# A change to a kernel

A Trainium2 kernel in raw Bass. Each change is traced through the code before it is run; then its result is given, and at the end why.

## The inputs

The reference program's inputs, by name, type and shape:

~~~text
x: float32 [64, 256, 257, 2]
L0_tok_sqrt_eig: float32 [1, 256, 257]
L0_tok_pct: float32 [257, 256, 256]
L0_attn_K: float32 [512, 512]
L0_attn_temperature: float32 [1]
L0_attn_bias: float32 [1]
L0_ffn_W: float32 [7, 160, 160]
L0_ffn_b: float32 [7, 160]
~~~

## The kernel

This version passes the check below. Parts that the changes do not touch are left out, as marked.

~~~python
from contextlib import ExitStack
import math
import numpy as np
import concourse.bass as bass
from concourse import mybir
F32 = mybir.dt.float32
F32R = mybir.dt.float32r
U32 = mybir.dt.uint32
BF16 = mybir.dt.bfloat16
ACT = mybir.ActivationFunctionType
ALU = mybir.AluOpType
AX_X = mybir.AxisListType.X
P = 128
NB, NLAT, MMAX, NLON = 64, 256, 257, 512
TILES = NLAT // P
CH = NLON // P
EPS = 1e-5
GM = 4
GROUPS = (MMAX - 1) // GM
RING1 = 8
SETS = 4
PARTS = GM // 2
LEAD = 20
HELD = 12
FROM = P - HELD * GM // 2
ROW = 40
OUT_LO, OUT_W = 128, 32
FAR = 1048576.0
HALF = NLON // 2
Q = NLON // 4
RE_EVEN, IM_EVEN, RE_ODD, IM_ODD = (0, Q + 1), (Q + 1, 2 * Q), (2 * Q, 3 * Q), (3 * Q, 4 * Q)
DFT_COLS = IM_ODD[1]
MID = 5
WCOLS = 2 * P
TJ = 8
MAGIC = 12582912.0
LAYERS = MID + 1
TOK = TJ * P
STEPS = NB * NLAT // TOK
TILES5 = 5
DVE_HI, ACT_HI = (0, 2, 4), (1, 3)
AHEAD = NB - 5
WEIGHTS = NB - 4
HIGHEST = 3.4028235e38
def wait(eng, sem, value):
    if isinstance(value, int) and value <= 0:
        return
    eng.wait_ge(sem, value)
class OnChip:
    def __init__(self, nc, ctx):
        def sb(name, shape, dt=F32):
            return ctx.enter_context(nc.sbuf_tensor(name, shape, dt))
# ... lines 53 to 60 left out
        self.bias = sb("bias", [P, 1])
        self.rows = sb("rows", [P, TILES])
        self.count_i = sb("count_i", [P, 1], U32)
        self.dc = sb("dc", [NB, NLAT])
        self.rec0 = sb("rec0", [P, 8, ROW])
        self.rec_filled = ctx.enter_context(nc.semaphore("rec_filled"))
        self.hold_at = (nc.sbuf_base + 31) // 32 * 32
        self.hold = sb("hold", [P, HELD * GM, NLAT])
    def add_ffn(self, nc, ctx):
        def sb(name, shape, dt=F32):
            return ctx.enter_context(nc.sbuf_tensor(name, shape, dt))
        self.W5 = sb("W5", [P, MID, P + 32])
        self.W7 = sb("W7", [P, P + 32])
        self.fb = sb("fb", [P, 13])
        self.sel = sb("sel", [64, 2])
        self.iota = sb("iota", [P, 16])
        self.Wf = sb("Wf", [P, MID, WCOLS])
        self.W1f = sb("W1f", [64, 4, P])
def stage1_spectrum(nc, const, xs_in, pct_in, se_in, K_in, FT_in, others, spec):
    with ExitStack() as ctx:
        def sb(name, shape, dt=F32):
            return ctx.enter_context(nc.sbuf_tensor(name, shape, dt))
        def sem(name):
            return ctx.enter_context(nc.semaphore(name))
        xg = sb("xg", [P, RING1, GM * 2, P])
        pg = sb("pg", [P, RING1, GM * 2, NLAT])
        cg = sb("cg", [P, SETS, GM * 2, P])
        se = sb("se", [P, MMAX * 2])
        stage = sb("stage", [P, 2, 2 * GM, NLAT])
        hold = const.hold
# ... lines 91 to 94 left out
        bank = [ctx.enter_context(nc.psum_tensor(f"s1b{i}", [P, 2, NLAT], F32)) for i in range(8)]
        se_loaded = sem("se_loaded")
        top_loaded = sem("top_loaded")
        top_scaled = sem("top_scaled")
        top_summed = sem("top_summed")
        top_kept = sem("top_kept")
        loaded = [sem(f"s1_loaded{i}") for i in range(RING1)]
        scaled = sem("s1_scaled")
        summed = sem("s1_summed")
        copied = sem("s1_copied")
        stored = [sem(f"s1_stored{i}") for i in range(2)]
        const_loaded = sem("const_loaded")
        pe_KF = sem("pe_KF")
        act_KF = sem("act_KF")
        pe_G = sem("pe_G")
        act_Ghi = sem("act_Ghi")
        dve_Glo = sem("dve_Glo")
        block = ctx.enter_context(nc.Block())
        KF_AFTER = {3: 0, 5: 1, 7: 2, 9: 3}
        G_AFTER = {11: 0, 13: 1, 15: 2, 17: 3}
        GLO_AFTER = {14: 0, 16: 1, 18: 2, 19: 3}
        def side(c):
            return bank[6 + c % 2][:, :, :].rearrange("p m w -> p (m w)")
        def groups(eng, group):
            for g in range(LEAD):
                group(g, g % RING1)
            with eng.Fori(LEAD, GROUPS - HELD - RING1 + 1, RING1) as g0:
                for u in range(RING1):
                    group(g0 + u, (LEAD + u) % RING1)
            for g in range(GROUPS - HELD, GROUPS):
                group(g, g % RING1)
        @block.sync
        def _(sp):
            def load(g, b):
                sp.dma_start(xg[:, b], xs_in[:, bass.ds(g * GM * 2, GM * 2), :]).then_inc(loaded[b], 16)
                sp.dma_start(pg[:, b], pct_in[:, bass.ds(g * GM * 2, GM * 2), :]).then_inc(loaded[b], 16)
            sp.dma_start(se[:, :], se_in).then_inc(se_loaded, 16)
            sp.dma_start(x_top, xs_in[:, GROUPS * GM * 2:, :]).then_inc(top_loaded, 16)
            sp.dma_start(p_top, pct_in[:, GROUPS * GM * 2:, :]).then_inc(top_loaded, 16)
            for b in range(RING1):
                load(b, b)
                if b == 1:
                    for dst, src in ((Kf, K_in), (FT, FT_in), *others):
                        sp.dma_start(dst, src).then_inc(const_loaded, 16)
            with nc.sync.Fori(RING1, GROUPS - RING1 + 1, RING1) as g0:
                for b in range(RING1):
                    sp.wait_ge(summed, g0 * PARTS + (b - RING1 + 1) * PARTS)
                    load(g0 + b, b)
        @block.vector
        def _(dve):
            def se_view(g):
                v = se[:, bass.ds(g * GM * 2, GM * 2)]
                return v.unsqueeze(2).to_broadcast([P, GM * 2, P])
            def group(g, b):
                if isinstance(g, int):
                    dve.wait_ge(loaded[b], 32 * (g // RING1) + 32)
                else:
                    dve.wait_ge(loaded[b], g * (32 // RING1) + (32 - b * (32 // RING1)))
                wait(dve, summed, (g - SETS + 1) * PARTS)
                nc.vector.tensor_tensor(
                    cg[:, b % SETS], xg[:, b], se_view(g), ALU.mult).then_inc(scaled, 1)
                if isinstance(g, int) and g in GLO_AFTER:
                    c = GLO_AFTER[g]
                    dve.wait_ge(act_Ghi, c + 1)
                    nc.vector.tensor_tensor(const.Glo[:, c], side(c), const.Ghi[:, c].bitcast(F32),
                                            ALU.subtract).then_inc(dve_Glo, 1)
            dve.wait_ge(se_loaded, 16)
            dve.wait_ge(top_loaded, 32)
            nc.vector.tensor_tensor(
                c_top, x_top,
                se[:, GROUPS * GM * 2:].unsqueeze(2).to_broadcast([P, 2, P]), ALU.mult).then_inc(top_scaled, 1)
            nc.vector.memset(const.rec0[:, :, 1:ROW], 0.0).then_inc(const.rec_filled, 1)
            nc.vector.memset(const.rec0[:, :, 0:1], FAR).then_inc(const.rec_filled, 1)
            groups(nc.vector, group)
        @block.tensor
        def _(pe):
            def group(g, b):
                sets = 3 if isinstance(g, int) and g < LEAD else SETS
                at = g % sets if isinstance(g, int) else b % SETS
                pe.wait_ge(scaled, g + 1)
                wait(pe, copied, (g - sets + 1) * PARTS)
                for part in range(PARTS):
                    for m in (2 * part, 2 * part + 1):
                        for h in range(2):
                            last = nc.tensor.matmul(bank[at * PARTS + part][:, m % 2, :],
                                                    cg[:, b % SETS, m * 2 + h, :], pg[:, b, m * 2 + h, :],
                                                    start=(h == 0), stop=(h == 1))
                    last.then_inc(summed, 1)
                if isinstance(g, int) and g in KF_AFTER:
                    c = KF_AFTER[g]
                    if c == 0:
                        pe.wait_ge(const_loaded, 16 * (2 + len(others)))
                        pe.wait_ge(top_kept, 1)
                    wait(pe, act_KF, c - 1)
                    for d in range(CH):
                        last = nc.tensor.matmul(side(c), Kf[:, d, c * P:(c + 1) * P], FT[:, d, :],
                                                start=(d == 0), stop=(d == CH - 1))
                    last.then_inc(pe_KF, 1)
                if isinstance(g, int) and g in G_AFTER:
                    c = G_AFTER[g]
                    pe.wait_ge(act_KF, CH)
                    wait(pe, dve_Glo, c - 1)
                    for e in range(CH):
                        last = nc.tensor.matmul(side(c), KF[:, e, c * P:(c + 1) * P], FT[:, e, :],
                                                start=(e == 0), stop=(e == CH - 1))
                    last.then_inc(pe_G, 1)
                if isinstance(g, int) and g == LEAD - 1:
                    pe.wait_ge(dve_Glo, CH)
                    pe.wait_ge(copied, LEAD * PARTS)
            pe.wait_ge(top_scaled, 1)
            for h in range(2):
                last = nc.tensor.matmul(bank[7][:, 1, :], c_top[:, h, :], p_top[:, h, :],
                                        start=(h == 0), stop=(h == 1))
            last.then_inc(top_summed, 1)
            groups(nc.tensor, group)
        @block.scalar
        def _(act):
            def group(g, b):
                first, lead = isinstance(g, int) and g == 0, isinstance(g, int) and g < LEAD
                held = isinstance(g, int) and g >= GROUPS - HELD
                at = g % 3 if lead else b % SETS
                half, row = (b // 2) % 2, (b % 2) * GM
                act.wait_ge(summed, g * PARTS + 1)
                if b % 2 == 0 and not held:
                    if isinstance(g, int):
                        wait(act, stored[half], 32 * (g // 4))
                    else:
                        act.wait_ge(stored[half], g * 8 - 16 * half)
                for j in range(PARTS):
                    if j > 0:
                        act.wait_ge(summed, g * PARTS + j + 1)
                    if first and j == 0:
                        nc.scalar.copy(const.dc[:, :], bank[0][0:NB, 0, :])
                    if held:
                        to = hold[:, (g - GROUPS + HELD) * GM + 2 * j:(g - GROUPS + HELD) * GM + 2 * j + 2, :]
                    else:
                        to = stage[:, half, row + 2 * j:row + 2 * j + 2, :]
                    nc.scalar.copy(to, bank[at * PARTS + j][:, :, :]).then_inc(copied, 1)
                    if first and j == 0:
                        act.wait_ge(copied, 1)
                        act.wait_ge(top_summed, 1)
                        nc.scalar.copy(stage[0:NB, 0, 0, :], bank[7][0:NB, 1, :]).then_inc(top_kept, 1)
                        act.wait_ge(top_kept, 1)
                if b % 2 == 1 and not held:
                    act.wait_ge(copied, g * PARTS + PARTS)
                    for c in range(2):
                        act.dma_start(spec[:, bass.ds(g * GM + (c * NLAT - GM), 2 * GM), :],
                                      stage[c * NB:(c + 1) * NB, half]).then_inc(stored[half], 16)
                if lead and g in KF_AFTER:
                    c = KF_AFTER[g]
                    act.wait_ge(pe_KF, c + 1)
                    nc.scalar.copy(KF[:, c], side(c)).then_inc(act_KF, 1)
                if lead and g in G_AFTER:
                    c = G_AFTER[g]
                    act.wait_ge(pe_G, c + 1)
                    nc.scalar.copy(const.Ghi[:, c], side(c)).then_inc(act_Ghi, 1)
            groups(nc.scalar, group)
            for half in range(2):
                act.wait_ge(stored[half], 32 * ((GROUPS - HELD) // 4))
def stage2_blocks(nc, const, ffn_consts, spec, recs, rs, out):
    with ExitStack() as ctx:
        def sb(name, shape, dt=F32):
            return ctx.enter_context(nc.sbuf_tensor(name, shape, dt))
        def sem(name):
            return ctx.enter_context(nc.semaphore(name))
# ... lines 260 to 268 left out
        sb("early", [P, 10752])
        def place(name, at, shape, dt=F32):
            return nc.alloc_sbuf_tensor_at(name, shape, dt, offset=at)
        xt = place("xt", early_at, [P, 4, 4, NLAT])
        sphi = place("sphi", early_at + 16384, [P, 2, CH, NLAT], F32R)
        splo = place("splo", early_at + 24576, [P, 2, CH, NLAT], F32R)
# ... lines 275 to 287 left out
        feat = place("feat", held_at + 39424, [P, TJ, 64])
        xin = place("xin", held_at + 41472, [64, TJ * P], F32R)
        y = place("y", held_at + 45568, [P, 512])
        h = sb("h", [P, 4, TILES, NLON])
        hhi = sb("hhi", [P, 2, TILES, NLON], F32R)
        hlo = sb("hlo", [P, 2, TILES, NLON], F32R)
        squares = sb("squares", [P, 2, TILES, NLON])
        keylo = sb("keylo", [P, CH, NLAT], F32R)
        rrow = sb("rrow", [P, 2, NLAT])
        lsc = sb("lsc", [P, TILES, NLAT])
        th = sb("th", [P, TILES, NLAT])
        lg = sb("lg", [P, TILES, NLAT])
        pr = sb("pr", [P, TILES, NLAT])
# ... lines 301 to 334 left out
        ps_dft = [ctx.enter_context(nc.psum_tensor(f"ps_dft{i}", [P, NLON], F32)) for i in range(2)]
        ps_k = [ctx.enter_context(nc.psum_tensor(f"ps_k{i}", [P, NLON], F32)) for i in range(2)]
        ps_av = [ctx.enter_context(nc.psum_tensor(f"ps_av{i}", [P, NLON], F32)) for i in range(2)]
        ps_l = ctx.enter_context(nc.psum_tensor("ps_l", [P, TILES, NLAT], F32))
        ps_pT = ctx.enter_context(nc.psum_tensor("ps_pT", [P, TILES, NLAT], F32))
# ... lines 340 to 344 left out
        consts_set = sem("consts_set")
# ... lines 346 to 349 left out
        dcT_set = sem("dcT_set")
        x_loaded = [sem(f"x_loaded{i}") for i in range(4)]
# ... lines 352 to 360 left out
        act_sphi = sem("act_sphi")
# ... lines 362 to 414 left out
        dve_res = sem("dve_res")
        dve_hot = sem("dve_hot")
        scattered = sem("scattered")
        block = ctx.enter_context(nc.Block())
        FIRST, LAST = -1, NB + 2
        LOOP = (7, NB - 5)
        def settled(eng):
            eng.nop(nofuse=True)
        def slots(eng, slot):
            for i in range(FIRST, LOOP[0]):
                slot(i, i % 4, lambda n: 0 <= n < NB)
            with eng.Fori(LOOP[0], LOOP[1] - 3, 4) as i0:
                for u in range(4):
                    slot(i0 + u, (LOOP[0] + u) % 4, lambda n: True)
            for i in range(LOOP[1], LAST + 1):
                slot(i, i % 4, lambda n: 0 <= n < NB)
        def steps(eng, body, phases=1):
            known = []
            def count_now():
                if not known:
                    eng.wait_ge(count_set, 2)
                    known.append(eng.value_load(const.count_i[0:1, 0:1], min_val=0, max_val=NB * NLAT))
                return known[0]
            body(0, 0, lambda: eng.If(count_now() > TOK))
            count = count_now()
            with eng.Fori(1, STEPS - 1 + phases, phases) as s0:
                for u in range(phases):
                    s = s0 + u
                    with eng.If(count > s * TOK):
                        body(s, (1 + u) % phases, lambda: eng.If(count > (s + 1) * TOK))
        @block.sync
        def _(sp):
            def load(n, k):
                sp.dma_start(xt[:, k].rearrange("p (h q) w -> p h (q w)", h=2),
                             spec[n].rearrange("(h p q) w -> p h (q w)", h=2, q=2)).then_inc(x_loaded[k], 16)
            for n in range(4):
                sp.dma_start(xt[0:FROM, n].rearrange("p (h q) w -> p h (q w)", h=2),
                             spec[n].rearrange("(h p q) w -> p h (q w)", h=2, q=2)[0:FROM]).then_inc(x_loaded[n], 16)
                for c in range(2):
                    sp.dma_start(xt[FROM:P, n, 2 * c:2 * c + 2, :].rearrange("p q w -> p (q w)"),
                                 const.hold[c * NB + n:c * NB + n + 1, :, :].rearrange("o (p q) w -> o p (q w)", q=2)
                                 ).then_inc(x_loaded[n], 16)
            def store_held(j0, j1):
                m0 = NLAT - HELD * GM
                for j in range(j0, j1):
                    for c in range(2):
                        sp.dma_start(spec[4:NB, c * NLAT + m0 + 8 * j:c * NLAT + m0 + 8 * j + 8, :],
                                     const.hold[c * NB + 4:c * NB + NB, 8 * j:8 * j + 8, :]).then_inc(hold_stored, 16)
            def empty_records(q0, q1):
                empty = recs.rearrange("(q p r) w -> q p r w", p=P, r=8)
                for q in range(q0, q1):
                    sp.dma_start(empty[q], const.rec0[:, :, :]).then_inc(rec_emptied, 16)
            store_held(0, 1)
            sp.wait_ge(const.rec_filled, 2)
            def load_records(s, u):
                sp.dma_start(rt[:, u], recs[bass.ds(s * TOK, TOK), :]
                             .rearrange("(p j) w -> p j w", p=P)).then_inc(rec_loaded[u], 16)
            def load_in_range(s, u):
                load_records(nc.s_assert_within(s, 0, STEPS - 1), u)
            def body(s, u, coming):
                with coming():
                    sp.wait_ge(rec_used, s + 1)
                    sp.nop(nofuse=True)
                    load_in_range(s + 1, 1 - u)
            def slot(i, k, has):
                if has(i):
                    sp.wait_ge(pool_rstd1, i + 1)
                    sp.dma_start(rs[i].rearrange("(p t) -> p t", p=P), rstd1[:, k, :]).then_inc(rs_written, 16)
                    wait(sp, dve_scaled, i - 1)
                    sp.wait_ge(rs_written, i * 16 + 16)
                    sp.dma_start(rrow[:, k % 2], rs[i].unsqueeze(0).to_broadcast([P, NLAT])).then_inc(rrow_loaded[k % 2], 16)
                if isinstance(i, int) and 0 <= i < 3:
                    store_held(1 + 2 * i, min(3 + 2 * i, 6))
                if isinstance(i, int) and i == 2:
                    sp.wait_ge(hold_stored, 16 * HELD)
                    for n in range(2):
                        sp.wait_ge(pe_dft, n * 2 + 2)
                        sp.wait_ge(act_sphi, n + 1)
                        sp.wait_ge(dve_splo, n + 1)
                        load(n + 4, n)
                if has(i) and has(i + 4) and not (isinstance(i, int) and i < 2):
                    sp.wait_ge(pe_dft, i * 2 + 2)
                    sp.wait_ge(act_sphi, i + 1)
                    sp.wait_ge(dve_splo, i + 1)
                    load(i + 4, k)
                if isinstance(i, int) and 2 <= i < 7:
                    empty_records((0, 1, 5, 9, 13)[i - 2], (1, 5, 9, 13, 16)[i - 2])
                if isinstance(i, int) and i == LOOP[1]:
                    for dst, src in ffn_consts:
                        sp.dma_start(dst, src).then_inc(ffn_loaded, 16)
                if isinstance(i, int) and i == AHEAD + 3:
                    for r in range(4):
                        sp.wait_ge(rec_sent[r], 32 * ((AHEAD - r + 3) // 4))
                    sp.wait_ge(rec_used, 1)
                    load_records(0, 0)
                if has(i - 2):
                    sp.wait_ge(act_out, (i - 2) * 2 + 2)
                    sp.dma_start(out[i - 2].rearrange("(t p) w -> p t w", p=P),
                                 o[:, k % 2]).then_inc(out_stored[k % 2], 16)
# ... lines 514 to 518 left out
        def _(pe):
            def product3(out_ap, pairs):
                n = len(pairs)
                for j, (whi, wlo, mhi, mlo) in enumerate(pairs):
                    nc.tensor.matmul(out_ap, whi, mhi, start=(j == 0), stop=False)
                    nc.tensor.matmul(out_ap, whi, mlo, start=False, stop=False)
                    last = nc.tensor.matmul(out_ap, wlo, mhi, start=False, stop=(j == n - 1))
                return last
            def keys(i, k):
                pe.wait_ge(act_sphi, i + 1)
                pe.wait_ge(dve_splo, i + 1)
                wait(pe, act_keyhi, i * 2)
                wait(pe, dve_keylo, i * 2)
                for b in range(2):
                    for e in (2 * b, 2 * b + 1):
                        last = product3(ps_k[b][:, (e % 2) * NLAT:(e % 2 + 1) * NLAT],
                                        [(Ghi[:, d, e * P:(e + 1) * P], Glo[:, d, e * P:(e + 1) * P],
                                          sphi[:, k % 2, d, :], splo[:, k % 2, d, :]) for d in range(CH)])
                    last.then_inc(pe_key, 1)
            def probs_T(n):
                pe.wait_ge(act_exp, n * 2 + 2)
                wait(pe, act_pThi, n * 2)
                wait(pe, dve_pTlo, n * 2)
                for t in range(TILES):
                    for s in range(TILES):
                        last = nc.tensor.transpose(ps_pT[:, s, t * P:(t + 1) * P],
                                                   pr[:, t, s * P:(s + 1) * P], ident[:, :])
                last.then_inc(pe_pT, 1)
            def inverse_dft(n, k):
                pe.wait_ge(x_loaded[k], n * 4 + (48 - 4 * k))
                for t in range(TILES):
                    wait(pe, dve_eo, (n - 1) * 4 + 2 * t + 2)
                    for src, cols in ((0, RE_EVEN), (2, IM_EVEN), (1, RE_ODD), (3, IM_ODD)):
                        last = nc.tensor.matmul(ps_dft[t][:, cols[0]:cols[1]], xt[:, k, src, t * P:(t + 1) * P],
                                                dft[:, cols[0]:cols[1]], start=True, stop=True)
                    last.then_inc(pe_dft, 1)
            def rank(n, k):
                pe.wait_ge(pool_mask, n * 4 + 4)
                wait(pe, dve_scaled, n + 3 if not isinstance(n, int) else min(n + 3, NB))
                if isinstance(n, int) and n >= NB - 2:
                    pe.wait_ge(act_pos, n)
                nc.tensor.matmul(ps_l[:, 0, 0:3], trib[:, :], mask3[:, k % 2, :], start=True, stop=False)
                nc.tensor.matmul(ps_l[:, 0, 0:3], ones[:, :], acc3[:, k % 2, :],
                                 start=False, stop=True).then_inc(pe_rank, 1)
            def logits(i, k):
                pe.wait_ge(act_keyhi, i * 2 + 2)
                pe.wait_ge(dve_keylo, i * 2 + 2)
                wait(pe, dve_scaled, i)
                wait(pe, act_pos, i - 2)
                for t in range(TILES):
                    last = product3(ps_l[:, t, :],
                                    [(keyhi[:, e, t * P:(t + 1) * P], keylo[:, e, t * P:(t + 1) * P],
                                      sphi[:, k % 2, e, :], splo[:, k % 2, e, :]) for e in range(CH)])
                last.then_inc(pe_logit, 1)
            def attend(n, k):
                pe.wait_ge(act_pThi, n * 2 + 2)
                pe.wait_ge(dve_pTlo, n * 2 + 2)
                pe.wait_ge(act_hhi, n + 1)
                pe.wait_ge(dve_hlo, n + 1)
                for t in range(TILES):
                    wait(pe, dve_h2, (n - 1) * 2 + t + 1)
                    product3(ps_av[t][:, :],
                             [(pThi[:, s, t * P:(t + 1) * P], pTlo[:, s, t * P:(t + 1) * P],
                               hhi[:, k % 2, s, :], hlo[:, k % 2, s, :]) for s in range(TILES)]).then_inc(pe_av, 1)
            def features_T(s):
                pe.wait_ge(feat_made, s * 5 + 5)
                pe.nop(nofuse=True)
                for j in range(TJ):
                    last = nc.tensor.transpose(ps_x[j // 4][0:64, (j % 4) * P:(j % 4 + 1) * P], feat[:, j, :], ident[:, :])
                last.then_inc(feat_T, 1)
            def first_tile(s, g):
                wait(pe, act_relu, s * (TILES5 * LAYERS) - 4 + g)
                if g < 4:
                    nc.tensor.matmul(ps_main[g][:, :], W1[:, g // 2, :], xin[:, (g % 2) * 512:(g % 2 + 1) * 512],
                                     start=True, stop=True).then_inc(pe_layer, 1)
                else:
                    for a in range(2):
                        last = nc.tensor.matmul(ps_main[4][:, :], W1[:, 2 + a, :], xin[:, a * 512:(a + 1) * 512],
                                                start=(a == 0), stop=(a == 1))
                    last.then_inc(pe_layer, 1)
            def first_layer(s):
                pe.wait_ge(xin_made, s * 2 + 2)
                for g in range(TILES5):
                    first_tile(s, g)
            def layer(s, L, after0=None, after1=None, between=None):
                w, src = L - 1, (L - 1) % 2
                def product(out_ap, cols, g, start, stop):
                    nc.tensor.matmul(out_ap, Whi[:, w, cols], act_hi[:, src, g], start=start, stop=False)
                    nc.tensor.matmul(out_ap, Whi[:, w, cols], act_lo[:, src, g], start=False, stop=False)
                    return nc.tensor.matmul(out_ap, Wlo[:, w, cols], act_hi[:, src, g], start=False, stop=stop)
                def split_ready(g):
                    pe.wait_ge(dve_lo, s * (TILES5 * MID) + (TILES5 * w + g + 1))
                def main(g, start):
                    split_ready(g)
                    return product(ps_main[g][:, :], slice(0, P), g, start, not start)
                def main_from_rest(g, stop):
                    at = slice(32 * g, 32 * g + 32)
                    return nc.tensor.matmul(ps_main[g][:, :], W5[at, w, 0:P], act_f[at, src, 4],
                                            start=not stop, stop=stop)
                def rest_from_main(g):
                    nc.tensor.matmul(ps_main[4][32 * g:32 * g + 32, :], W5[:, w, P:P + 32], act_f[:, src, g],
                                     start=True, stop=False)
                main(0, True)
                if after0 is not None:
                    after0()
                main(1, True)
                if after1 is not None:
                    after1()
                pe.wait_ge(act_relu, s * (TILES5 * LAYERS) + TILES5 * L)
                for g in range(2):
                    main_from_rest(g, True).then_inc(pe_layer, 1)
                for g in range(2, 4):
                    main_from_rest(g, False)
                for g in range(2, 4):
                    main(g, False).then_inc(pe_layer, 1)
                if between is not None:
                    between()
                for g in range(4):
                    rest_from_main(g)
                split_ready(4)
                product(ps_main[4][:, :], slice(P, 2 * P), 4, False, True).then_inc(pe_layer, 1)
            def last_layer(s):
                src = (LAYERS - 1) % 2
                pe.wait_ge(act_relu, s * (TILES5 * LAYERS) + TILES5 * LAYERS)
                for g in range(4):
                    nc.tensor.matmul(ps_y[32 * g:32 * g + 32, :], W7[:, 0:32], act_f[:, src, g],
                                     start=True, stop=False)
                nc.tensor.matmul(ps_y[:, :], W7[:, 32:32 + P], act_f[:, src, 4],
                                 start=False, stop=True).then_inc(pe_y, 1)
            def results_T(s):
                pe.wait_ge(act_y, s + 1)
                for c in range(4):
                    last = nc.tensor.matmul(ps_x[0][:, c * 4:c * 4 + 4], y[:, c * P:(c + 1) * P], ident[:, 0:P:32],
                                            start=True, stop=True)
                last.then_inc(pe_yT, 1)
            def body(s, u, coming):
                opening = isinstance(s, int)
# ... lines 656 to 668 left out
            def after_first():
                pe.wait_ge(dve_h2, 2 * NB - 1)
                first_tile(0, 3)
            def after_second():
                pe.wait_ge(dve_h2, 2 * NB)
                first_tile(0, 4)
            def slot(i, k, has):
                ending = isinstance(i, int) and i >= NB
                if has(i):
                    keys(i, k)
                if has(i - 1):
                    probs_T(i - 1)
                if has(i - 3) and not (ending and i > NB):
                    rank(i - 3, (k + 1) % 4)
                if ending and i == NB:
                    pe.wait_ge(xin_made, 2)
                    pe.wait_ge(dve_eo, 4 * NB)
                    first_tile(0, 0)
                    first_tile(0, 1)
                if has(i + 1):
                    inverse_dft(i + 1, (k + 1) % 4)
                if has(i):
                    logits(i, k)
                if isinstance(i, int) and i == NB - 1:
                    pe.wait_ge(ffn_loaded, 16 * len(ffn_consts))
                    pe.wait_ge(weight_lo, 4)
                    features_T(0)
                if has(i - 1):
                    attend(i - 1, (k + 3) % 4)
                if ending and i == NB + 1:
                    first_tile(0, 2)
                    layer(0, 1, after_first, after_second, lambda: rank(NB - 2, (NB - 2) % 4))
            pe.wait_ge(consts_set, 5)
            for t in range(TILES):
                last = nc.tensor.transpose(ps_l[:, t, 0:NB], const.dc[:, t * P:(t + 1) * P], ident[0:NB, 0:NB])
            last.then_inc(pe_dcT, 1)
            pe.wait_ge(dcT_set, 1)
            slots(nc.tensor, slot)
            steps(nc.tensor, body)
        @block.scalar
        def _(act):
            def round_half(a):
                nc.scalar.copy(xin[:, a * 512:(a + 1) * 512], ps_x[a][0:64, :]).then_inc(xin_made, 1)
            def round_in(s):
                act.wait_ge(feat_T, s + 1)
                for a in range(2):
                    round_half(a)
            def relu(s, L, tiles=range(TILES5)):
                for g in tiles:
                    act.wait_ge(pe_layer, s * (TILES5 * LAYERS) + (TILES5 * L + g + 1))
                    col = (L if g < 4 else 6 + L)
                    nc.scalar.activation(act_f[:, L % 2, g], ps_main[g][:, :], ACT.Relu,
                                         bias=fb[:, col:col + 1]).then_inc(act_relu, 1)
                    if L < LAYERS - 1 and g in ACT_HI:
                        nc.scalar.activation(act_hi[:, L % 2, g], ps_main[g][:, :], ACT.Relu,
                                             bias=fb[:, col:col + 1]).then_inc(act_hi_made, 1)
            def copy_y(s):
                act.wait_ge(pe_y, s + 1)
                nc.scalar.copy(y[:, :], ps_y[:, :]).then_inc(act_y, 1)
            def body(s, u, coming):
                for L in range(2, LAYERS - 1):
# ... lines 730 to 741 left out
            def squares2(n, r2):
                wait(act, pool_rstd2, n - 1)
                wait(act, act_var2, n * 2)
                for t in range(TILES):
                    act.wait_ge(dve_h2, n * 2 + t + 1)
                    nc.scalar.activation(squares[:, 1, t], h2[:, r2, t], ACT.Square, scale=1.0 / math.sqrt(NLON),
                                         accum_out=var2[:, r2, t:t + 1]).then_inc(act_var2, 1)
            def places(n, r2=None):
                r2 = n % 2 if r2 is None else r2
                act.wait_ge(pe_rank, n + 1)
                wait(act, pool_idx, (n - 1) * 3)
                nc.scalar.copy(pos[:, r2, :], ps_l[:, 0, 0:3]).then_inc(act_pos, 1)
# ... lines 754 to 764 left out
            def slot(i, k, has):
                ending = isinstance(i, int) and i >= NB
                if isinstance(i, int) and i == WEIGHTS:
                    act.wait_ge(ffn_loaded, 16 * len(ffn_consts))
                    act.wait_ge(hold_stored, 16 * HELD)
                    nc.scalar.copy(W1h[:, :, :], const.W1f[:, :, :]).then_inc(weight_hi, 1)
                    nc.scalar.copy(Whi[:, :, :], const.Wf[:, :, :]).then_inc(weight_hi, 1)
                if has(i - 1):
                    n, r2 = i - 1, (k + 1) % 2
# ... lines 774 to 783 left out
                if has(i):
                    act.wait_ge(pe_key, i * 2 + 1)
                    wait(act, pe_logit, i)
                    nc.scalar.copy(keyhi[:, 0:2, :].rearrange("p e w -> p (e w)"), ps_k[0][:, :]).then_inc(act_keyhi, 1)
                if has(i + 1):
                    n, k1 = i + 1, (k + 1) % 4
                    act.wait_ge(x_loaded[k1], n * 4 + (48 - 4 * k1))
                    wait(act, pe_logit, n - 1)
                    nc.scalar.copy(sphi[:, k1 % 2], xt[:, k1]).then_inc(act_sphi, 1)
                if has(i):
                    act.wait_ge(pe_key, i * 2 + 2)
                    nc.scalar.copy(keyhi[:, 2:4, :].rearrange("p e w -> p (e w)"), ps_k[1][:, :]).then_inc(act_keyhi, 1)
                if has(i - 1):
                    n = i - 1
                    act.wait_ge(pe_pT, n + 1)
# ... lines 799 to 808 left out
                if has(i + 1):
                    n = i + 1
                    for t in range(TILES):
                        act.wait_ge(pe_dft, n * 2 + t + 1)
                        wait(act, dve_eo, (n - 1) * 4 + 2 * t + 2)
                        nc.scalar.copy(od[:, t, :], ps_dft[t][:, HALF:NLON]).then_inc(act_od, 1)
                if has(i):
                    act.wait_ge(dve_h, i * 3 + 3)
                    wait(act, pe_av, (i - 1) * 2)
                    nc.scalar.copy(hhi[:, k % 2], h[:, k]).then_inc(act_hhi, 1)
                if ending and i == NB + 1:
                    relu(0, 0, range(2, TILES5))
# ... lines 821 to 847 left out
        def _(dve):
# ... lines 849 to 864 left out
            def split_tile(s, L, g):
                if g in DVE_HI:
                    dve.wait_ge(act_relu, s * (TILES5 * LAYERS) + (TILES5 * L + g + 1))
                    nc.vector.tensor_copy(act_hi[:, L % 2, g], act_f[:, L % 2, g]).then_inc(dve_hi, 1)
                    dve.wait_ge(dve_hi, s * (len(DVE_HI) * MID) + (len(DVE_HI) * L + DVE_HI.index(g) + 1))
                else:
                    dve.wait_ge(act_hi_made, s * (len(ACT_HI) * MID) + (len(ACT_HI) * L + ACT_HI.index(g) + 1))
                nc.vector.tensor_tensor(act_lo[:, L % 2, g], act_f[:, L % 2, g],
                                        act_hi[:, L % 2, g].bitcast(F32), ALU.subtract).then_inc(dve_lo, 1)
            def split(s, L):
                for g in range(TILES5):
                    split_tile(s, L, g)
# ... lines 877 to 922 left out
            def mix_tile(n, k, t):
                dve.wait_ge(pe_av, n * 2 + t + 1)
                nc.vector.scalar_tensor_tensor(out=h2[:, k % 2, t], in0=ps_av[t][:, :],
                                               scalar=rsum[:, t:t + 1], in1=h[:, (k + 2) % 4, t],
                                               op0=ALU.mult, op1=ALU.add).then_inc(dve_h2, 1)
            def sums(n, r2):
                dve.wait_ge(act_exp, n * 2 + 2)
                nc.vector.reciprocal(rsum[:, :], ssum[:, r2, :]).then_inc(dve_rsum, 1)
                dve.wait_ge(dve_rsum, n + 1)
                wait(dve, act_out, (n - 1) * 2)
            def scaled_part(n, r2):
                dve.wait_ge(pool_rstd2, n + 1)
                wait(dve, pool_rec, (n - 1) * 4)
                wait(dve, pool_above, n - 1)
                for t in range(TILES):
                    nc.vector.tensor_scalar(x2[:, r2, t, :], h2[:, r2, t, 0:P], rstd2[:, r2, t:t + 1], None,
                                            ALU.mult).then_inc(dve_x2, 1)
            def weighted(n, r2):
                dve.wait_ge(dve_x2, n * 2 + 2)
                wait(dve, dve_v4, n)
                for t in range(TILES):
                    last = nc.vector.scalar_tensor_tensor(out=wb[:, t, :], in0=x2[:, r2, t, 64:128], scalar=0.5,
                                                          in1=w16[:, :], op0=ALU.is_gt, op1=ALU.mult)
                last.then_inc(dve_wb, 1)
            def maxima(n, r2):
                dve.wait_ge(dve_wb, n + 1)
                nc.vector.tensor_reduce(v4[:, r2, :], wb[:, :, :].rearrange("p t (g w) -> p (t g) w", w=16),
                                        AX_X, ALU.max).then_inc(dve_v4, 1)
            def slot(i, k, has):
                ending = isinstance(i, int) and i >= NB
                if isinstance(i, int) and i == WEIGHTS:
                    dve.wait_ge(hold_stored, 16 * HELD)
                    split_weights()
                    nc.vector.memset(feat[:, :, :], 0.0).then_inc(start, 1)
# ... lines 957 to 974 left out
                        keylo[:, 0:2, :].rearrange("p e w -> p (e w)"), ps_k[0][:, :],
                        keyhi[:, 0:2, :].bitcast(F32).rearrange("p e w -> p (e w)"), ALU.subtract).then_inc(dve_keylo, 1)
                if has(i + 1):
                    n, k1 = i + 1, (k + 1) % 4
                    dve.wait_ge(act_sphi, n + 1)
                    wait(dve, pe_logit, n - 1)
                    nc.vector.tensor_tensor(splo[:, k1 % 2], xt[:, k1], sphi[:, k1 % 2].bitcast(F32),
                                            ALU.subtract).then_inc(dve_splo, 1)
                if has(i):
                    dve.wait_ge(act_keyhi, i * 2 + 2)
                    nc.vector.tensor_tensor(
                        keylo[:, 2:4, :].rearrange("p e w -> p (e w)"), ps_k[1][:, :],
                        keyhi[:, 2:4, :].bitcast(F32).rearrange("p e w -> p (e w)"), ALU.subtract).then_inc(dve_keylo, 1)
                if has(i - 1):
# ... lines 989 to 991 left out
                    for s in range(TILES):
                        nc.vector.scalar_tensor_tensor(out=pTlo[:, s, :], in0=ps_pT[:, s, :],
                                                       scalar=rstd1[:, (k + 3) % 4, s:s + 1],
                                                       in1=pThi[:, s, :].bitcast(F32),
                                                       op0=ALU.mult, op1=ALU.subtract).then_inc(dve_pTlo, 1)
                if isinstance(i, int) and i == NB - 1:
                    dve.wait_ge(start, 1)
# ... lines 999 to 1077 left out
            def body(s, u, coming):
                pool.wait_ge(rec_used, s + 2)
                pool.nop(nofuse=True)
                for j in range(TJ):
                    nc.gpsimd.indirect_dma_start(
                        out=out_rows, out_offset=bass.IndirectOffsetOnAxis(ap=dest[:, j:j + 1], axis=0),
                        in_=oc[:, j, :], in_offset=None, bounds_check=NB * NLAT * (NLON // OUT_W) - 1,
                        oob_is_err=False).then_inc(scattered, 16)
                pool.wait_ge(scattered, s * (16 * TJ) + 16 * TJ)
                pool.sem_inc(oc_free, 1)
# ... lines 1088 to 1169 left out
            def slot(i, k, has):
                ending = isinstance(i, int) and i >= NB
                if has(i):
                    pool.wait_ge(act_var1, i * 2 + 2)
                    wait(pool, pool_rstd1, i)
                    settled(pool)
                    nc.gpsimd.tensor_scalar(ve[:, 0, :], var1[:, k % 2, :], EPS, None, ALU.add).then_inc(pool_ve, 1)
                    pool.wait_ge(pool_ve, i + 1 + (max(i - 2, 0) if isinstance(i, int) else i - 2))
                    wait(pool, rs_written, i * 16 - 48)
                    nc.gpsimd.tensor_tensor(rstd1[:, k, :], ve[:, 0, :], mhalf[:, :], ALU.pow).then_inc(pool_rstd1, 1)
                if has(i - 3) and not ending:
                    marks(i - 3, k + 1)
                    fill_record(i - 3, (k + 1) % 4, (k + 1) % 2)
                if has(i - 2) and not ending:
                    root2(i - 2, k % 2)
                if has(i - 3) and not ending:
                    send(i - 3, (k + 1) % 4, (k + 1) % 2)
                if ending and i == NB:
                    n = NB - 3
                    marks(n, n)
                    fill_record(n, n % 4, n % 2)
                    send(n, n % 4, n % 2)
                    for m in (NB - 2, NB - 1):
                        root2(m, m % 2)
                        marks(m, m)
                    for m in (NB - 2, NB - 1):
                        fill_record(m, m % 4, m % 2)
                        send(m, m % 4, m % 2)
# ... lines 1198 to 1206 left out
            def nest(s):
                with nc.gpsimd.If(count > s * TOK):
                    body(s, 0, None)
                    if s + 1 < STEPS:
                        nest(s + 1)
            nest(1)
def build(nc, xs, pct, se, K, FT, temp, bias, W1, Wm, W5, W7, fb, dft, band, w16, row, tri, ident, sel, iota, out):
    ctx = ExitStack()
    with ctx:
        spec = nc.dram_tensor("spec", (NB, 2 * NLAT, NLAT), F32, kind="Internal").ap()
        recs = nc.dram_tensor("recs", (NB * NLAT, ROW), F32, kind="Internal").ap()
        const = OnChip(nc, ctx)
# ... lines 1219 to 1221 left out
        rs = nc.dram_tensor("rs", (NB, NLAT), F32, kind="Internal").ap()
# ... lines 1223 to 1227 left out
def constants():
    p = np.arange(P)[:, None].astype(np.float64)
    dft = np.zeros((P, DFT_COLS))
    def angle(odd, j):
        return 2 * np.pi * np.mod((2 * p + odd) * j[None, :], NLON) / NLON
# ... lines 1233 to 1243 left out
    w16 = np.tile(16.0 - np.arange(16), 4)[None, :].repeat(P, 0)
# ... lines 1245 to 1247 left out
    for at in (0, 32):
# ... lines 1249 to 1254 left out
def inverse_transform():
    d = np.arange(NLON)[:, None].astype(np.float64)
    p = np.arange(P)[None, :].astype(np.float64)
    F = np.zeros((NLON, CH, P))
    for odd in range(2):
        angle = 2 * np.pi * np.mod((2 * p + odd) * d, NLON) / NLON
        F[:, odd] = 2.0 * np.cos(angle)
        F[:, 2 + odd] = -2.0 * np.sin(angle)
    F[:, 0, 0] = np.cos(np.pi * d[:, 0])
    F[:, 2, 0] = 0.0
    return np.ascontiguousarray(F.reshape(CH, P, NLON).transpose(1, 0, 2), dtype=np.float32)
def ffn_layout(W, b):
    T = W.transpose(0, 2, 1)
# ... lines 1268 to 1292 left out
def kernel(**inputs):
# ... lines 1294 to 1300 left out
    K = np.asarray(inputs["L0_attn_K"]).reshape(CH, P, NLON).transpose(1, 0, 2)
# ... lines 1302 to 1306 left out
    for name, a in arrays.items():
        a = np.ascontiguousarray(a)
        sent[f"in_{name}_dram"] = a
        args.append(nc.dram_tensor(f"in_{name}_dram", a.shape, mybir.dt.from_np(a.dtype), kind="ExternalInput").ap())
    args.append(nc.dram_tensor("out_0_dram", (NB, NLAT, NLON), F32, kind="ExternalOutput").ap())
# ... lines 1312 to 1315 left out
~~~

## The check

Each version is built for the chip and then run in the instruction-level simulator with its race detector on. The run must end, and the outputs must be finite and agree with the reference within bounds. A version can fail by a data race, a semaphore race, a deadlock, NaN or inf, wrong values, a read of memory that it has not written, or a refusal by the build. The simulator fills memory that was never written with NaN and refuses most reads of bytes that still belong to an earlier tile. The race detector takes semaphore waits and drains, with what follows from them, as order. Queue order serves between TensorE's matmuls and transposes, except in the row-tile case below; on another engine it does not order a compute instruction's write after an earlier compute instruction's read, whatever the distance. It also counts as data races, when nothing orders them, two engines on one PSUM bank and 32-partition quadrant, reads included; two matmuls from different row tiles of one tiling mode into one bank and quadrant; and two Pool instructions in which different Q7 cores both read or both write the same 16 partitions, the cores being counted from each operand's start partition. A wait on an engine's compute instruction covers its earlier compute instructions. Most reads of SBUF or PSUM bytes last written under another tensor's name are refused, padding included.

## Change 1, to the kernel above

~~~diff
--- before.py
+++ after.py
@@ -64,6 +64,8 @@
         self.dc = sb("dc", [NB, NLAT])
         self.rec0 = sb("rec0", [P, 8, ROW])
         self.rec_filled = ctx.enter_context(nc.semaphore("rec_filled"))
+        self.x0 = sb("x0", [P, 4, NLAT])
+        self.x0_loaded = ctx.enter_context(nc.semaphore("x0_loaded"))
         self.hold_at = (nc.sbuf_base + 31) // 32 * 32
         self.hold = sb("hold", [P, HELD * GM, NLAT])
     def add_ffn(self, nc, ctx):
@@ -99,6 +101,7 @@
         top_summed = sem("top_summed")
         top_kept = sem("top_kept")
         loaded = [sem(f"s1_loaded{i}") for i in range(RING1)]
+        half_loaded = [sem(f"s1_half{i}") for i in range(2)]
         scaled = sem("s1_scaled")
         summed = sem("s1_summed")
         copied = sem("s1_copied")
@@ -113,6 +116,10 @@
         KF_AFTER = {3: 0, 5: 1, 7: 2, 9: 3}
         G_AFTER = {11: 0, 13: 1, 15: 2, 17: 3}
         GLO_AFTER = {14: 0, 16: 1, 18: 2, 19: 3}
+        def first_held(eng, c, m0, m1):
+            eng.dma_start(const.x0[FROM + m0 // 2:FROM + m1 // 2, 2 * c:2 * c + 2, :].rearrange("p q w -> p (q w)"),
+                          hold[c * NB:c * NB + 1, m0:m1, :].rearrange("o (p q) w -> o p (q w)", q=2)
+                          ).then_inc(const.x0_loaded, 16)
         def side(c):
             return bank[6 + c % 2][:, :, :].rearrange("p m w -> p (m w)")
         def groups(eng, group):
@@ -125,6 +132,11 @@
                 group(g, g % RING1)
         @block.sync
         def _(sp):
+            def load_half(g, b, part):
+                at = slice(part * GM, part * GM + GM)
+                first = g * GM * 2 + part * GM
+                sp.dma_start(xg[:, b, at], xs_in[:, first:first + GM, :]).then_inc(half_loaded[part], 16)
+                sp.dma_start(pg[:, b, at], pct_in[:, first:first + GM, :]).then_inc(half_loaded[part], 16)
             def load(g, b):
                 sp.dma_start(xg[:, b], xs_in[:, bass.ds(g * GM * 2, GM * 2), :]).then_inc(loaded[b], 16)
                 sp.dma_start(pg[:, b], pct_in[:, bass.ds(g * GM * 2, GM * 2), :]).then_inc(loaded[b], 16)
@@ -136,23 +148,47 @@
                 if b == 1:
                     for dst, src in ((Kf, K_in), (FT, FT_in), *others):
                         sp.dma_start(dst, src).then_inc(const_loaded, 16)
-            with nc.sync.Fori(RING1, GROUPS - RING1 + 1, RING1) as g0:
+            with nc.sync.Fori(RING1, GROUPS - 2 * RING1 + 1, RING1) as g0:
                 for b in range(RING1):
                     sp.wait_ge(summed, g0 * PARTS + (b - RING1 + 1) * PARTS)
                     load(g0 + b, b)
+            for g in range(GROUPS - RING1, GROUPS):
+                sp.wait_ge(summed, (g - RING1 + 1) * PARTS)
+                if g < GROUPS - 1:
+                    load(g, g % RING1)
+                else:
+                    load_half(g, g % RING1, 0)
+                    load_half(g, g % RING1, 1)
+            for half in range(2):
+                sp.wait_ge(stored[half], 32 * ((GROUPS - HELD) // 4))
+            sp.dma_start(const.x0[0:FROM].rearrange("p (h q) w -> p h (q w)", h=2),
+                         spec[0].rearrange("(h p q) w -> p h (q w)", h=2, q=2)[0:FROM]).then_inc(const.x0_loaded, 16)
+            for m0, m1 in ((0, (HELD - 2) * GM), ((HELD - 2) * GM, (HELD - 1) * GM), ((HELD - 1) * GM, HELD * GM)):
+                sp.wait_ge(copied, (GROUPS - HELD) * PARTS + m1 // 2)
+                for c in range(2 if m1 < HELD * GM else 1):
+                    first_held(sp, c, m0, m1)
         @block.vector
         def _(dve):
             def se_view(g):
                 v = se[:, bass.ds(g * GM * 2, GM * 2)]
                 return v.unsqueeze(2).to_broadcast([P, GM * 2, P])
             def group(g, b):
-                if isinstance(g, int):
+                if isinstance(g, int) and g < GROUPS - 1:
                     dve.wait_ge(loaded[b], 32 * (g // RING1) + 32)
+                elif isinstance(g, int):
+                    pass
                 else:
                     dve.wait_ge(loaded[b], g * (32 // RING1) + (32 - b * (32 // RING1)))
                 wait(dve, summed, (g - SETS + 1) * PARTS)
-                nc.vector.tensor_tensor(
-                    cg[:, b % SETS], xg[:, b], se_view(g), ALU.mult).then_inc(scaled, 1)
+                if isinstance(g, int) and g == GROUPS - 1:
+                    for part in range(PARTS):
+                        dve.wait_ge(half_loaded[part], 32)
+                        at = slice(part * GM, part * GM + GM)
+                        nc.vector.tensor_tensor(
+                            cg[:, b % SETS, at], xg[:, b, at], se_view(g)[:, at], ALU.mult).then_inc(scaled, 1)
+                else:
+                    nc.vector.tensor_tensor(
+                        cg[:, b % SETS], xg[:, b], se_view(g), ALU.mult).then_inc(scaled, 1)
                 if isinstance(g, int) and g in GLO_AFTER:
                     c = GLO_AFTER[g]
                     dve.wait_ge(act_Ghi, c + 1)
@@ -174,6 +210,8 @@
                 pe.wait_ge(scaled, g + 1)
                 wait(pe, copied, (g - sets + 1) * PARTS)
                 for part in range(PARTS):
+                    if part > 0 and isinstance(g, int) and g == GROUPS - 1:
+                        pe.wait_ge(scaled, g + 2)
                     for m in (2 * part, 2 * part + 1):
                         for h in range(2):
                             last = nc.tensor.matmul(bank[at * PARTS + part][:, m % 2, :],
@@ -249,6 +287,8 @@
                     act.wait_ge(pe_G, c + 1)
                     nc.scalar.copy(const.Ghi[:, c], side(c)).then_inc(act_Ghi, 1)
             groups(nc.scalar, group)
+            act.wait_ge(copied, GROUPS * PARTS)
+            first_held(act, 1, (HELD - 1) * GM, HELD * GM)
             for half in range(2):
                 act.wait_ge(stored[half], 32 * ((GROUPS - HELD) // 4))
 def stage2_blocks(nc, const, ffn_consts, spec, recs, rs, out):
@@ -291,7 +331,7 @@
         h = sb("h", [P, 4, TILES, NLON])
         hhi = sb("hhi", [P, 2, TILES, NLON], F32R)
         hlo = sb("hlo", [P, 2, TILES, NLON], F32R)
-        squares = sb("squares", [P, 2, TILES, NLON])
+        squares = sb("squares", [P, 2, TILES, NLON], BF16)
         keylo = sb("keylo", [P, CH, NLAT], F32R)
         rrow = sb("rrow", [P, 2, NLAT])
         lsc = sb("lsc", [P, TILES, NLAT])
@@ -418,6 +458,15 @@
         block = ctx.enter_context(nc.Block())
         FIRST, LAST = -1, NB + 2
         LOOP = (7, NB - 5)
+        def spectrum_of(n, k):
+            return const.x0[:, :, :] if isinstance(n, int) and n == 0 else xt[:, k]
+        def wait_spectrum(eng, n, k):
+            if isinstance(n, int) and n == 0:
+                eng.wait_ge(const.x0_loaded, 16 * 7)
+            elif k == 0:
+                eng.wait_ge(x_loaded[0], n * 4)
+            else:
+                eng.wait_ge(x_loaded[k], n * 4 + (48 - 4 * k))
         def settled(eng):
             eng.nop(nofuse=True)
         def slots(eng, slot):
@@ -447,7 +496,7 @@
             def load(n, k):
                 sp.dma_start(xt[:, k].rearrange("p (h q) w -> p h (q w)", h=2),
                              spec[n].rearrange("(h p q) w -> p h (q w)", h=2, q=2)).then_inc(x_loaded[k], 16)
-            for n in range(4):
+            for n in range(1, 4):
                 sp.dma_start(xt[0:FROM, n].rearrange("p (h q) w -> p h (q w)", h=2),
                              spec[n].rearrange("(h p q) w -> p h (q w)", h=2, q=2)[0:FROM]).then_inc(x_loaded[n], 16)
                 for c in range(2):
@@ -545,11 +594,12 @@
                                                    pr[:, t, s * P:(s + 1) * P], ident[:, :])
                 last.then_inc(pe_pT, 1)
             def inverse_dft(n, k):
-                pe.wait_ge(x_loaded[k], n * 4 + (48 - 4 * k))
+                wait_spectrum(pe, n, k)
+                x = spectrum_of(n, k)
                 for t in range(TILES):
                     wait(pe, dve_eo, (n - 1) * 4 + 2 * t + 2)
                     for src, cols in ((0, RE_EVEN), (2, IM_EVEN), (1, RE_ODD), (3, IM_ODD)):
-                        last = nc.tensor.matmul(ps_dft[t][:, cols[0]:cols[1]], xt[:, k, src, t * P:(t + 1) * P],
+                        last = nc.tensor.matmul(ps_dft[t][:, cols[0]:cols[1]], x[:, src, t * P:(t + 1) * P],
                                                 dft[:, cols[0]:cols[1]], start=True, stop=True)
                     last.then_inc(pe_dft, 1)
             def rank(n, k):
@@ -674,6 +724,9 @@
                 first_tile(0, 4)
             def slot(i, k, has):
                 ending = isinstance(i, int) and i >= NB
+                if isinstance(i, int) and i == 0:
+                    pe.wait_ge(consts_set, 5)
+                    pe.wait_ge(dcT_set, 1)
                 if has(i):
                     keys(i, k)
                 if has(i - 1):
@@ -698,11 +751,9 @@
                 if ending and i == NB + 1:
                     first_tile(0, 2)
                     layer(0, 1, after_first, after_second, lambda: rank(NB - 2, (NB - 2) % 4))
-            pe.wait_ge(consts_set, 5)
             for t in range(TILES):
                 last = nc.tensor.transpose(ps_l[:, t, 0:NB], const.dc[:, t * P:(t + 1) * P], ident[0:NB, 0:NB])
             last.then_inc(pe_dcT, 1)
-            pe.wait_ge(dcT_set, 1)
             slots(nc.tensor, slot)
             steps(nc.tensor, body)
         @block.scalar
@@ -787,9 +838,9 @@
                     nc.scalar.copy(keyhi[:, 0:2, :].rearrange("p e w -> p (e w)"), ps_k[0][:, :]).then_inc(act_keyhi, 1)
                 if has(i + 1):
                     n, k1 = i + 1, (k + 1) % 4
-                    act.wait_ge(x_loaded[k1], n * 4 + (48 - 4 * k1))
+                    wait_spectrum(act, n, k1)
                     wait(act, pe_logit, n - 1)
-                    nc.scalar.copy(sphi[:, k1 % 2], xt[:, k1]).then_inc(act_sphi, 1)
+                    nc.scalar.copy(sphi[:, k1 % 2], spectrum_of(n, k1)).then_inc(act_sphi, 1)
                 if has(i):
                     act.wait_ge(pe_key, i * 2 + 2)
                     nc.scalar.copy(keyhi[:, 2:4, :].rearrange("p e w -> p (e w)"), ps_k[1][:, :]).then_inc(act_keyhi, 1)
@@ -978,7 +1029,7 @@
                     n, k1 = i + 1, (k + 1) % 4
                     dve.wait_ge(act_sphi, n + 1)
                     wait(dve, pe_logit, n - 1)
-                    nc.vector.tensor_tensor(splo[:, k1 % 2], xt[:, k1], sphi[:, k1 % 2].bitcast(F32),
+                    nc.vector.tensor_tensor(splo[:, k1 % 2], spectrum_of(n, k1), sphi[:, k1 % 2].bitcast(F32),
                                             ALU.subtract).then_inc(dve_splo, 1)
                 if has(i):
                     dve.wait_ge(act_keyhi, i * 2 + 2)
~~~

### Trace

1. Hunks in order, no judgement.
 - `OnChip`: new `x0` [P,4,256] F32 (4096 B per partition) and semaphore `x0_loaded`, allocated before `hold_at`.
 - Stage 1 semaphores: `half_loaded` (two); helper `first_held` copies hold rows of n=0 into `x0`.
 - SP stage 1: `load_half`; Fori shortened to g0 = 8..48; groups 56..63 unrolled, 63 in halves; then DMAs into `x0`.
 - DVE: group 63 as two `tensor_tensor`, each incrementing `scaled`.
 - PE: group 63, part 1 waits `scaled` g+2.
 - ACT: one `first_held` after the groups.
 - Stage 2: `squares` becomes BF16; `spectrum_of` and `wait_spectrum` serve PE, ACT and DVE; the xt load of n=0 goes; `consts_set` and `dcT_set` waits on PE move to slot 0.

2. Space. Stage 2: `squares` was 2·2·512·4 = 8192 B and is now 4096 B; `x0` adds 4096 B, so the net is zero, and 4096 is a multiple of 32, so `hold_at` alignment is unaffected. Stage 1 has `x0` without that saving. Printed there, apart from `bias`, `rows` and `count_i` (16 B together): xg 32768, pg 65536, cg 16384, se 2056, stage 16384, hold 49152, rec0 1280, dc 1024, total 184584, plus 4096 for `x0` = 188680. The tensors in left-out lines 53 to 60 prevent a total against about 212992 B; growth is 4 KiB. Some refusal risk stays open.

3. Do the loop bounds still cover every group? Fori(8, 49, 8) gives 8, 16, .., 48, covering 8..55; the Python loop covers 56..63. In the loop `g0 * PARTS + (b - 7) * PARTS` is (g-7)·2; the unrolled wait is the same: g=56 gives 98, g=63 gives 112, meaning group 55 is summed. Its cell xg[:,7], pg[:,7] is then free, because PE waited `scaled` before summing. Coverage is complete.

4. Group 63 counts. `load_half` part 0 loads source rows 504..507, part 1 rows 508..511, into cell indices 0..3 and 4..7. Each part gives its own semaphore 32, and DVE waits 32 on each, so no partial count can pass early. `loaded[7]` is simply not used for 63. `scaled` is 63 after group 62, then 64 and 65. PE waits g+1 = 64 for part 0 and g+2 = 65 for part 1. PE reads index `m * 2 + h`: part 0 has m=0,1, indices 0..3; part 1 indices 4..7. The pg half is covered by the same 32. DVE writes cg[:,3] after `summed` ≥ (63-4+1)·2 = 120, so group 59's reads are done. While PE reads cg indices 0..3, DVE writes 4..7: disjoint bytes. `se_view(g)[:, at]` gives [P,4,P], matching the other operands.

5. Could the halves deadlock? SP's 112 on `summed` needs only group 55; DVE's 120 needs group 59; PE's `copied` needs (63-4+1)·2 = 120, from ACT copies of group 59. No cycle closes.

6. x0 contents. The first DMA fills partitions 0..103 from spec[0]; FROM = 128-24 = 104, so m runs 0..207, exactly the 52 groups stored. SP waits `stored[half]` ≥ 32·13 = 416; 26 pairs over two halves at 32 each give 416, the full total. Chunks: (0,40) goes to partitions 104..123, (40,44) to 124..125, (44,48) to 126..127. For c=0 and 1 they fill columns 2c, 2c+1. Everything in `x0` is written, under its own name.

7. Is hold written before those reads? `copied` is 104 after group 51. The waits are 104+20 = 124 (groups 52..61), 126 and 128, the last being GROUPS·PARTS. ACT's own DMA waits 128 as well. Each wait is on ACT copies that increment on completion, so the rows are there.

8. `x0_loaded`: 1 + 2 + 2 + 1 on SP, 1 on ACT, seven DMAs, 112. The consumer waits `16 * 7`, the whole total. The Trainium skill warns that with DMAs sharing a semaphore only the full count proves that data landed; here an intermediate count is never used. The DMAs may outlive stage 1, but source and destination are const tensors and spec[0], which `store_held` (spec[4:NB]) never writes.

9. Later overwrite of hold. `feat` lies over the hold, and DVE's memset of it waits `hold_stored`. Does that cover the x0 reads? ACT waits `x0_loaded` before `act_sphi` reaches 1, and DVE waits `act_sphi` for n=0 long before WEIGHTS, so the order follows transitively. ACT's weight copies come after its own wait.

10. Stage 2 counts. `x_loaded[0]` now begins with load(4,0): n=4 needs 16 = n·4; n=8 needs 32; n=60 needs 240, fifteen loads. For k=1, n=1: 4+48-4 = 48, three DMAs; n=5: 64. In the Fori, n is at least 8, so the n==0 arm is never needed there. PE and ACT both call `wait_spectrum`; DVE reads x0 after `act_sphi`, ordered through ACT. Both inputs of DVE's subtract start at partition 0.

11. Moved PE waits. Transposes into `ps_l` and inverse_dft(0) in slot -1 now precede `consts_set` and `dcT_set`. Can PE overwrite `ps_l` while it is being read? In slot -1 only `inverse_dft` runs; it writes `ps_dft`, other tensors (each 2 KiB, one bank). `logits(0)` writes `ps_l` in slot 0, after `dcT_set`. `keys(0)` also follows both waits.

12. What do the early instructions read? `const.dc`, `ident`, `x0`, `dft`. Is `ident` or `dft` one of the five `consts_set` items? Those lines are left out. Stage 1 loads `others` and PE waits `const_loaded` for all of them, which fits ident and dft arriving there; `trib` and `ones`, read only in `rank`, look like the set items. A second open point: a DVE or ACT reader of dcT may have relied on PE's old wait through `pe_dft`; those lines are left out too. Neither yields a fault on the printed lines.

13. `squares` in BF16: ACT writes it as elementwise output with `accum_out=var2`. The Trainium skill states that the accumulator adds the fp32 results, so the variance should not lose precision. No printed line reads `squares` back. A builder check on low-precision output beside an accumulator cannot be excluded, though var2 is the accumulating operand.

14. Weighing. No certain fault was found. The riskiest new access is PE's slot -1 read of constants before `consts_set`; for the `ps_l` side, `pe.wait_ge(dcT_set, 1)` at slot 0 closes it. The `x0` reads are closed by `eng.wait_ge(const.x0_loaded, 16 * 7)`. What remains is a race through unseen dcT or constant lines, then a stage 1 space refusal. The forecast is that the version passes.

Verdict before the run: it passes the check (chance of passing: 73 in 100).

### Result

The version passed the check. It also gave the right result on a Trainium2 chip.

## Why change 1 passed

A near version failed with a semaphore race:

~~~text
SemaphoreRace: DVE (I-528) waits for semaphore $114 s1_loaded7 >= 256, which can be met by SP (I-260) (incremented it to 240), SP (I-261) (incremented it to 256) and also by SP (I-262) (incremented it to 272), SP (I-263) (incremented it to 288): on hardware the wait may pass after either.
~~~

From that version to this one:

~~~diff
--- before.py
+++ after.py
@@ -102,4 +102,5 @@
         top_kept = sem("top_kept")
         loaded = [sem(f"s1_loaded{i}") for i in range(RING1)]
+        half_loaded = [sem(f"s1_half{i}") for i in range(2)]
         scaled = sem("s1_scaled")
         summed = sem("s1_summed")
@@ -135,6 +136,6 @@
                 at = slice(part * GM, part * GM + GM)
                 first = g * GM * 2 + part * GM
-                sp.dma_start(xg[:, b, at], xs_in[:, first:first + GM, :]).then_inc(loaded[b], 16)
-                sp.dma_start(pg[:, b, at], pct_in[:, first:first + GM, :]).then_inc(loaded[b], 16)
+                sp.dma_start(xg[:, b, at], xs_in[:, first:first + GM, :]).then_inc(half_loaded[part], 16)
+                sp.dma_start(pg[:, b, at], pct_in[:, first:first + GM, :]).then_inc(half_loaded[part], 16)
             def load(g, b):
                 sp.dma_start(xg[:, b], xs_in[:, bass.ds(g * GM * 2, GM * 2), :]).then_inc(loaded[b], 16)
@@ -173,6 +174,8 @@
                 return v.unsqueeze(2).to_broadcast([P, GM * 2, P])
             def group(g, b):
-                if isinstance(g, int):
+                if isinstance(g, int) and g < GROUPS - 1:
                     dve.wait_ge(loaded[b], 32 * (g // RING1) + 32)
+                elif isinstance(g, int):
+                    pass
                 else:
                     dve.wait_ge(loaded[b], g * (32 // RING1) + (32 - b * (32 // RING1)))
@@ -180,5 +183,5 @@
                 if isinstance(g, int) and g == GROUPS - 1:
                     for part in range(PARTS):
-                        dve.wait_ge(loaded[b], 32 * (g // RING1) + 32 + 32 * part)
+                        dve.wait_ge(half_loaded[part], 32)
                         at = slice(part * GM, part * GM + GM)
                         nc.vector.tensor_tensor(
~~~

The easiest place to break was group 63, whose cell is now filled by two pairs of DMAs while DVE starts on the first pair.

The near version put all four DMAs on `loaded[b]`. Groups 7, 15, .., 55 leave `loaded[7]` at 7·32 = 224. The four DMAs then raise it to 240, 256, 272 and 288, the values in the message. For part 0, DVE waited `32 * (g // RING1) + 32 + 32 * part` = 256. SP issues all four with no wait between, so increments of I-262 and I-263 can make up the 256 before part 0 has landed.

The message states the rule as a wait that different increments can meet. The Trainium skill's DMA page gives the chip's side: DMAs in flight on one semaphore can fill each other's count. A chip run of the near version is not shown.

Here each part has its own semaphore through `.then_inc(half_loaded[part], 16)`. DVE waits `dve.wait_ge(half_loaded[part], 32)`, the whole of what two DMAs give, so no other increment can satisfy it. Earlier groups on `loaded[b]` are safe because SP waits `summed` before reloading a cell, and that follows DVE's full-count wait. `x0_loaded` likewise is waited at 16·7 = 112, the total of its seven DMAs.

The trace in hindsight. Step 4 decided it: "Each part gives its own semaphore 32" and "no partial count can pass early" is the very point at which the near version failed. Step 8 makes the same check for `x0_loaded`, seven DMAs and 112, recounted.



The pass settles the open doubts: the space total of step 2, the early constants and the dcT readers of step 12, and the BF16 `squares` with its accumulator in step 13. Step 12 guessed from left-out lines which constants `consts_set` covers, and step 9 took the place of `held_at` from them. Step 14 ranked the constants as the riskiest access, though the two halves were the place where a near version broke.

To carry over. When one load is split so that a consumer can start on its first part, check that each part has its own semaphore, or that the wait is for the full count of every DMA in flight on the shared one, or that each increment it does not count is ordered after the wait or after the increments it counts.
